# A change to a kernel

A Trainium2 kernel in Tile. Each change is traced through the code before it is run; then its result is given, and at the end why.

## The inputs

From the reference program:

~~~python
kernel_name = 'mk_adaln_ffn_d1_seqx_r4_4a0a41'
~~~

The reference program's inputs, by name, type and shape:

~~~text
x: float32 [2, 1024, 256]
cond_1024: float32 [2, 256]
L0_cond_Wx: float32 [256, 256]
L0_cond_Wh: float32 [256, 256]
L0_cond_b: float32 [256]
L0_ffn_gate_w: float32 [8, 256]
L0_ffn_wg: float32 [8, 1024, 256]
L0_ffn_wu: float32 [8, 1024, 256]
L0_ffn_wd: float32 [8, 256, 1024]
~~~

## The kernel

This version passes the check below. Parts that the changes do not touch are left out, as marked.

~~~python
from contextlib import ExitStack
import concourse.bass as bass
import concourse.tile as tile
from concourse import mybir
from concourse.bass import ds
from concourse._compat import with_exitstack
F32 = mybir.dt.float32
F32R = mybir.dt.float32r
F16 = mybir.dt.float16
I32 = mybir.dt.int32
U32 = mybir.dt.uint32
AF = mybir.ActivationFunctionType
ALU = mybir.AluOpType
AX = mybir.AxisListType
PSUM = bass.MemoryType.PSUM
DRAM = bass.MemoryType.DRAM
P = 128
D = 256
NT = 2048
L = 16
R = 16
E = 8
FF = 1024
# ... lines 24 to 37 stand in the diff
        self.tc, self.engine = tc, engine
    def __getattr__(self, name):
        f = getattr(self.engine, name)
        return lambda *a, **k: self.tc.keep_in_program_order(f(*a, **k))
@with_exitstack
def rnn_moe(ctx, tc, xT, xrows, h0T, Wx, Wh, b, gw, W, out):
    nc = tc.nc
    pe = tc.keep_in_program_order
    vec, act, pool = (InOrder(tc, e) for e in (nc.vector, nc.scalar, nc.gpsimd))
    cst = ctx.enter_context(tc.tile_pool(name="cst", bufs=1))
    dram = ctx.enter_context(tc.tile_pool(name="dram", bufs=1, space=DRAM))
    ov = ctx.enter_context(tc.tile_pool(name="ov", bufs=1))
# ... lines 50 to 52 left out
    ig = cst.tile([P, 2, P + E], F32, name="ig")
    ident = cst.tile([P, P], F32, name="ident")
    iota_i = cst.tile([P, P], I32, name="iota_i")
    iota_f = cst.tile([P, P], F32, name="iota_f")
    part_i = cst.tile([P, R], I32, name="part_i")
    tokp1 = cst.tile([P, R], F32, name="tokp1")
    iota16 = cst.tile([P, P], F16, name="iota16")
    trash = cst.tile([P, E * SPE // MT, MT], F32, name="trash").rearrange("p a b -> p (a b)")
    trash_i = cst.tile([P, E * SPE // MT, MT], I32, name="trash_i")
# ... lines 62 to 68 stand in the diff
    def constants(part):
        if part == 0:
            vec.tensor_copy(iota_f, iota_i)
            vec.tensor_copy(tokp1, part_i)
            vec.tensor_scalar(ident, iota_f, 1.0, tokp1[:, 0:1], ALU.add, ALU.is_equal)
        elif part == 1:
            vec.tensor_scalar(upper, iota_f, 1.0, tokp1[:, 0:1], ALU.add, ALU.is_gt)
            vec.tensor_copy(ig[:, 0, 0:P], ident)
            vec.tensor_copy(ig[:, 1, E : P + E], ident)
            vec.tensor_copy(iota16, iota_f)
        elif part == 2:
            vec.tensor_copy(trash, trash_i.rearrange("p a b -> p (a b)"))
# ... lines 81 to 89 stand in the diff
    gp = wctx.enter_context(tc.tile_pool(name="gp", bufs=13))
    rt = wctx.enter_context(tc.tile_pool(name="rt", bufs=2))
    pgu = wctx.enter_context(tc.tile_pool(name="pgu", bufs=4, space=PSUM))
    ptp = wctx.enter_context(tc.tile_pool(name="ptp", bufs=2, space=PSUM))
    py = wctx.enter_context(tc.tile_pool(name="py", bufs=1, space=PSUM))
    def pgu_tile():
        return pgu.tile([P, 512], F32, name="pgu_t", tag="pgu")
    def ptr_tile():
        return ptp.tile([P, 512], F32, name="ptr", tag="ptr")
    def y_tile(i):
        return py.tile([P, 512], F32, name=f"yb{i}")
    def raw_tile():
        return rawp.tile([P, 2048], F32, name="raw", tag="raw")
    def split_tiles():
        t = {}
        for nm in ("gu_g", "gu_u"):
            t[nm] = [wpool.tile([P, 2, FF], F32R, name=f"{nm}{i}", tag=f"{nm}{i}") for i in range(2)]
        t["d"] = [wpool.tile([P, NIC, D], F32R, name=f"wd{i}", tag=f"wd{i}") for i in range(2)]
        return t
    def flat(t):
        return t.rearrange("p a c -> p (a c)")
    NAMES = ("gu_g", "gu_u", "d")
    def split_piece(t, raws, n, eng):
        c, o = n // 2, n % 2 * 1024
        hi, lo = (flat(v)[:, o : o + 1024] for v in t[NAMES[c]])
        raw = raws[c][:, o : o + 1024]
        pe(nc.scalar.copy(hi, raw))
        pe(eng.tensor_tensor(lo, raw, hi.bitcast(F32), ALU.subtract))
# ... lines 118 to 125 stand in the diff
    def scatter_index(si, v, e_):
        vec.scalar_tensor_tensor(e_, v, 0.0, trash[:, 0 : v.shape[1]], ALU.is_equal, ALU.mult)
        vec.scalar_tensor_tensor(si, v, -1.0, e_, ALU.add, ALU.add)
    early = split_tiles()
    hall = [flat(t).bitcast(F32).rearrange("p (r c) -> p r c", r=R) for t in early["gu_g"]]
    xs = [flat(t).bitcast(F32) for t in early["gu_u"]]
    spare = [flat(t) for t in early["d"]]
    w_first = split_tiles()
    xp = wctx.enter_context(tc.tile_pool(name="xp", bufs=2))
    def token_parts(pool, n):
        return [pool.tile([P, 2, n * P], F32R, name=f"{nm}{n}") for nm in ("xhi", "xlo")]
    def transpose_tokens(x, tiles, which, ks, pt=None, engines=(nc.scalar, nc.vector)):
        n = len(ks) * len(which) * P
        pt = ptr_tile()[:, 0:n] if pt is None else pt[:, 0:n]
        pt = pt.rearrange("p (k i c) -> p k i c", k=len(ks), i=len(which))
        for m, k in enumerate(ks):
            for j, i in enumerate(which):
                pe(nc.tensor.transpose(pt[:, m, j, :], tiles[i][:, k * (P + E) : k * (P + E) + P], ident))
        c = slice(which[0] * P, (which[-1] + 1) * P)
        kk = slice(ks[0], ks[-1] + 1)
        pf = pt.rearrange("p k i c -> p k (i c)")
        hi, lo = (t[:, kk, c] for t in x)
        engines[0].copy(hi, pf)
        engines[1].tensor_tensor(lo, pf, hi.bitcast(F32), ALU.subtract)
# ... lines 150 to 152 left out
    rows2 = ov.tile([P, GRP * ROW], F32, name="rows2")
    wx = rp.tile([P, 2, D], F32, name="wx")
    wh = rp.tile([P, 2, D], F32, name="wh")
    bs = rp.tile([P, 2], F32, name="bs")
    h0 = rp.tile([P, 2, 2], F32, name="h0")
    zl = cst.tile([P, P], F32, name="zl")
    warm = rt.tile([P, 1], F32, name="warm")
    vec.memset(zl, 0.0)
    def load_x(eng, a, c):
        for k in range(2):
            eng.dma_start(xs[k][:, a:c], xT[k * P : (k + 1) * P, a:c])
# ... lines 164 to 177 left out
    def start_output():
        nc.sync.dma_start(out[0:NT, :], xrows)
        nc.sync.dma_start(out[NT : NT + MT * P, :], xrows[0 : MT * P, :])
    wh16 = rp.tile([P, 2, D], F16, name="wh16")
    wxs = [rp.tile([P, 2, D], F32R, name=f"wx{i}") for i in range(2)]
    xparts = [
        [spare[0][:, o + i * 512 : o + (i + 1) * 512].rearrange("p (k t) -> p k t", k=2) for i in range(2)]
        for o in (0, 1024)
    ]
    xw = [
        hidp.tile([P, 512], F32R, name=nm, tag=nm).bitcast(F32).rearrange("p (j i t) -> p j i t", j=2, i=2)
        for nm in ("hh", "hl")
        for _ in range(4)
    ]
    acc = [[pgu_tile()[:, 0:P] for j in range(2)] for a in range(2)]
    pos_ps = y_tile(0)[:, 0 : (GRP + 1) * E].rearrange("p (i e) -> p i e", e=E)
    inv_ps = y_tile(1)[:, 0:P]
# ... lines 195 to 198 left out
    for _ in range(2):
# ... lines 200 to 203 left out
    def x_first(i):
        r = S0 + i
        pt = ptr_tile()[:, 0 : 2 * P].rearrange("p (j t) -> p j t", j=2)
# ... lines 207 to 209 left out
        vec.tensor_tensor(xw[r // 2][:, :, i, :], pt, bs.unsqueeze(2).to_broadcast([P, 2, P]), ALU.add)
    def x_split(n, k, eng, low=pool):
# ... lines 212 to 214 left out
        (act.copy if eng is act else eng.tensor_copy)(hi, x)
        low.tensor_tensor(lo, x, hi.bitcast(F32), ALU.subtract)
    def x_product(n, j):
        m = order[n]
        pt = ptr_tile()[:, 0 : 2 * P]
        ops = [(wxs[a][:, k, j * P : (j + 1) * P], xparts[n % 2][c][:, k, :]) for k in range(2) for a, c in ((0, 0), (1, 0), (0, 1))]
        for i, (l, r) in enumerate(ops):
            pe(nc.tensor.matmul(pt, lhsT=l, rhs=r, start=(i == 0), stop=(i == len(ops) - 1)))
        return pt
    def x_store(n, j, pt):
        vec.tensor_scalar(xw[order[n]][:, j].rearrange("p i t -> p (i t)"), pt, bs[:, j : j + 1], None, ALU.add)
    def seed(s, fresh=None):
        sh = 3 - s // L
        r = s % L
        for j in range(2):
            to = bq(acc[s % 2][j])[:, :, sh:64]
            if j == 1 and fresh is not None:
                vec.tensor_scalar(to, bq(fresh[:, r % 2 * P : (r % 2 + 1) * P])[:, :, 0 : 64 - sh], bs[:, j : j + 1], None, ALU.add)
            else:
# ... lines 234 to 243 stand in the diff
    for g in range(R // GRP):
        o = (g % 2) * 4 * GRP * P
        gr = {"r0": g * GRP, "n": GRP}
        space = rows2 if g == 2 else xs[g % 3 % 2][:, 0 : GRP * ROW]
        gr["rows"] = space.rearrange("p (i c) -> p i c", c=ROW)
        gr["am"], gr["bv"] = (hot_space[:, o + c * 2 * GRP * P : o + (c + 1) * 2 * GRP * P].rearrange("p (i m) -> p i m", m=P) for c in range(2))
        groups.append(gr)
# ... lines 251 to 255 left out
        pt = ptr_tile()[:, 0:ROW]
# ... lines 257 to 264 left out
    def route_choice(gr):
        n = gr["n"]
        gr["oh"] = oh = rt.tile([P, n, 2, E], F32, name="oh")
        vec.tensor_tensor(
            oh,
            iota_f[:, 0:E].unsqueeze(1).unsqueeze(1).to_broadcast([P, n, 2, E]),
            gr["mi"][:, :, 0:2].unsqueeze(3).to_broadcast([P, n, 2, E]),
            ALU.is_equal,
        )
        vec.tensor_tensor(sel[:, gr["r0"] : gr["r0"] + n, :], oh[:, :, 0, :], oh[:, :, 1, :], ALU.add)
        gr["dl"] = dl = rt.tile([P, n], F32, name="dl")
        vec.tensor_tensor(dl, gr["mx"][:, :, 1], gr["mx"][:, :, 0], ALU.subtract)
    def rows_out(gr, cs):
        a, b = gr["r0"] * P, (gr["r0"] + gr["n"]) * P
        to = rows_e if b <= NA * P else rows_d
        for o, e in cs:
            nc.sync.dma_start(to[a:b, o:e].rearrange("(i p) c -> p i c", p=P), gr["rows"][:, :, o:e])
    def early_rows(g, eng):
        a, b = g * GRP * P, (g + 1) * GRP * P
        eng.dma_start(rows_d[a:b, :], rows_e[a:b, :])
# ... lines 285 to 287 left out
    def route_position(gr):
        n, r0 = gr["n"], gr["r0"]
        w = n + 1
        ops = [(ones16, base.unsqueeze(1).to_broadcast([P, w, E]), pos_ps), (upper, sel[:, r0 : r0 + n, :], pos_ps[:, 0:n, :])]
        for r in range(r0 + n):
            m = max(0, r - r0 + 1)
            ops.append((ones16, sel[:, r : r + 1, :].to_broadcast([P, w - m, E]), pos_ps[:, m:w, :]))
        for m, (l, x, o) in enumerate(ops):
# ... lines 296 to 298 left out
    def route_code(gr, between=iter(())):
# ... lines 300 to 302 left out
        next(rows)
        vec.tensor_tensor(tmp, gr["oh"], pos_ps[:, 0:n, :].unsqueeze(2).to_broadcast([P, n, 2, E]), ALU.mult)
        code = rt.tile([P, n, 2], F32, name="code")
        next(rows)
        vec.tensor_reduce(code, tmp, AX.X, ALU.add)
        next(rows)
        big = 1.5 * 2.0**23 * P
        vv = rt.tile([P, n, 2], F32, name="vv")
        vec.tensor_scalar(vv, code, 0.5 - P / 2, big, ALU.add, ALU.add)
        next(rows, None)
        gr["v"] = v = rt.tile([P, 2 * n], F32, name="v")
        vec.tensor_scalar(v, vv.rearrange("p i c -> p (i c)"), -big, 1.0 / P, ALU.add, ALU.mult)
        gr["m"] = m = rt.tile([P, 2 * n], F32, name="m")
        next(rows, None)
        vec.scalar_tensor_tensor(m, v, -float(P), code.rearrange("p i c -> p (i c)"), ALU.mult, ALU.add)
        if gr["r0"] + n == NA:
            vec.tensor_scalar(gap, pos_ps[:, n, 0:1], -1.0 / P, float(ET), ALU.mult, ALU.add)
            vec.tensor_scalar(base[:, 0:1], gap, 0.0, None, ALU.max)
    def route_onehot(gr, part, js=range(2 * GRP)):
        for j in js:
            if part == 0:
                r = gr["r0"] + j // 2
                vec.tensor_scalar(gr["bv"][:, j, :], iota16, gr["v"][:, j : j + 1], tokp1[:, r : r + 1], ALU.is_equal, ALU.mult)
            else:
                vec.tensor_scalar(gr["am"][:, j, :], iota16, gr["m"][:, j : j + 1], None, ALU.is_equal)
    def route_slots(gr, i):
        for c in range(2):
            first = gr["r0"] + i == 0 and c == 0
            last = gr["r0"] + i == R - 1 and c == 1
            pe(nc.tensor.matmul(inv_ps, lhsT=gr["am"][:, 2 * i + c, :], rhs=gr["bv"][:, 2 * i + c, :], start=first, stop=last, skip_group_check=True))
    def route_rows(gr, between):
        n, ex = gr["n"], gr["ex"]
        sm = rt.tile([P, n], F32, name="sm")
        vec.tensor_scalar(sm, ex, 1.0, None, ALU.add)
        yield
        pr = rt.tile([P, n, 2], F32, name="pr")
        vec.reciprocal(pr[:, :, 0], sm)
        yield
        vec.tensor_tensor(pr[:, :, 1], ex, pr[:, :, 0], ALU.mult)
        ohp = rt.tile([P, n, 2, E], F32, name="ohp")
        pool.tensor_tensor(ohp, gr["oh"], pr.unsqueeze(3).to_broadcast([P, n, 2, E]), ALU.mult)
        pool.tensor_tensor(gr["rows"][:, :, P : P + E], ohp[:, :, 0, :], ohp[:, :, 1, :], ALU.add)
        yield
        for f in between:
            f()
            yield
    def gather(idx, rows=rows_d):
        xg = gp.tile([P, ROW], F32, name="xg")
        nc.gpsimd.indirect_dma_start(
            out=xg, out_offset=None, in_=rows[:, :],
            in_offset=bass.IndirectOffsetOnAxis(ap=idx, axis=0),
        )
        return xg
    def scatter(idx, y):
        return nc.gpsimd.indirect_dma_start(
            out=out[:, :], out_offset=bass.IndirectOffsetOnAxis(ap=idx, axis=0),
            in_=y, in_offset=None, compute_op=ALU.add,
        )
    def early_slots():
        gather_index(gidx[:, 0:ET], inv_ps[:, 0:ET])
        vec.tensor_copy(inv_e, inv_ps[:, 0:ET])
        eq_e = rt.tile([P, ET], F32, name="eq_e")
        scatter_index(sidx[:, 0:ET], inv_e, eq_e)
        early_tiles.extend(gather(gidx[:, i : i + 1], rows_e) for i in range(ET))
    x4 = token_parts(xp, MT)
# ... lines 368 to 378 stand in the diff
        nc.sync.dma_start(first_raws[e][c], W[e][:, c * 2048 : (c + 1) * 2048])
    def first_weights(c, o):
        hi, lo = (flat(v) for v in w_first[NAMES[c]])
        raw = first_raws[0][c]
        cc = slice(o, o + 512)
        if c == 0:
            pool.tensor_copy(hi[:, cc], raw[:, cc])
        else:
            act.copy(hi[:, cc], raw[:, cc])
        (pool if c == 0 else vec).tensor_tensor(lo[:, cc], raw[:, cc], hi[:, cc].bitcast(F32), ALU.subtract)
    todo = {}
    def at(step, f, *args):
        todo.setdefault(step, []).append(lambda: f(*args))
    def run(step):
        for t in sorted(t for t in todo if t <= step):
            for f in todo.pop(t):
                f()
    for c in range(3):
        at(16 + c, first_load, 0, c)
        at(36 + 4 * c, first_load, 1, c)
# ... lines 399 to 404 stand in the diff
            at(r + 49, route_tile, gr, r)
            at(min(r + 50, 64), route_max, gr, r)
        if g == R // GRP - 1:
            before = groups[g - 1]
            at(64, route_choice, gr)
            at(64.1, route_exp, gr)
            at(64.1, act.activation, warm, zl[:, 0:1], AF.Silu)
            at(64, rows_out, gr, ((0, P), (P + E, ROW)))
            at(64.12, route_position, gr)
            at(64.12, route_onehot, before, 0, range(4))
            at(64.12, route_code, gr, iter([lambda j=j: route_onehot(before, 0, range(j, j + 2)) for j in (4, 6)]))
            at(64.12, rows_out, gr, ((P, P + E),))
            at(64.3, route_onehot, before, 1)
            at(65.15, route_onehot, gr, 0)
            at(65.3, route_onehot, gr, 1)
            for i in range(gr["n"]):
                at(67.6, route_slots, before, i)
            for i in range(gr["n"]):
                at(68.1, route_slots, gr, i)
            continue
        at(t0 + 1, route_choice, gr)
        at(t0 + (1.5, 1.5, 1.9)[g], route_exp, gr)
        at(t0 + (2, 2, 2.5)[g], route_position, gr)
        at(t0 + (2, 2, 2.5)[g], route_code, gr)
        at(t0 + 1.5, rows_out, gr, ((0, P), (P + E, ROW)))
        at(t0 + (2, 2, 2.5)[g], rows_out, gr, ((P, P + E),))
        if g == 2:
            continue
        at(t0 + 3, route_onehot, gr, 0)
        at((t0 + 4, t0 + 3)[g], route_onehot, gr, 1)
        for i in range(gr["n"]):
            at(t0 + (6, 4.9)[g], route_slots, gr, i)
    at(60.95, early_slots)
    at(64, early_turn, 0)
    at(64, early_turn, 1)
    at(56, early_rows, 0, nc.sync)
    at(64.9, early_rows, 1, act)
    at(68.15, all_slots)
# ... lines 443 to 450 left out
    vec.tensor_copy(flat(wxs[0]), flat(wx))
    vec.tensor_tensor(flat(wxs[1]), flat(wx), flat(wxs[0]).bitcast(F32), ALU.subtract)
# ... lines 453 to 460 left out
    for s in range(S0, 64):
        if s > S0:
            blocks = [(0, 0), (1, 0), (0, 1), (1, 1)] if s % 2 == 0 else [(0, 0), (0, 1), (1, 0), (1, 1)]
            w = wh16 if s < S16 else wh
            for i, (j, k) in enumerate(blocks):
# ... lines 466 to 475 left out
        elif s < S16:
            pt = ptr_tile()[:, 0:P]
            for _ in range(2):
# ... lines 479 to 484 left out
        elif s >= 48:
# ... lines 486 to 502 left out
            for k in range(2):
                x_split(2, k, act)
        n = (s - S0 + 6) // 2
        if n < R // 2:
            x_split(n, (s - S0) % 2, act)
        run(s)
    df = ov.tile([P, 2, 2, 63], F32, name="df")
# ... lines 510 to 562 stand in the diff
        def products(lhs_rhs, pt=None, terms=((0, 0), (1, 0), (0, 1)), first=True):
            if pt is None:
                pt = pgu_tile()
            for i, j in terms:
                for n, (a, b) in enumerate(lhs_rhs):
                    pe(nc.tensor.matmul(
                        pt, lhsT=a[i], rhs=b[j],
                        start=(first and i + j + n == 0), stop=(j == 1 and n == len(lhs_rhs) - 1), skip_group_check=True))
            return pt
        def gated(pg, pu):
            g = hidp.tile([P, 512], F32, name="g", bufs=2)[:, 0 : pg.shape[1]]
            nc.scalar.activation(g, pg, AF.Silu)
            nc.vector.tensor_tensor(g, g, pu, ALU.mult)
            return g
# ... lines 577 to 649 stand in the diff
                    else:
                        pg, pu = (products(ab, p, ((0, 0), (1, 0)), ab is pairs[0]) for ab, p in zip(pairs, pt))
                        between()
                        for ab, p in zip(pairs, (pg, pu)):
                            products(ab, p, ((0, 1),))
                else:
                    c = slice(s * 512, (s + 1) * 512)
                    a = slice(0, P)
                    pg, pu = (products([(pick(x, k, a), pick(w[nm], k, c)) for k in range(2)]) for nm in NAMES[:2])
                u.hid[s] = pg, pu
            def gate(u, s):
                u.hid[s] = gated(*u.hid[s])
                if u.main:
                    u.hid[s] = halves(u.hid[s])
            def middle(u, s):
                if not u.main:
                    pt = ptr_tile()
                    for i in range(4):
                        c = slice(i * P, (i + 1) * P)
                        pe(nc.tensor.transpose(pt[:, c], u.hid[s][:, c], ident))
                    u.hid[s] = halves(pt)
            def back(u, s, which=range(4)):
                if s == 0:
                    ys = [t.rearrange("p (m d) -> p m d", d=D) for t in u.banks()]
# ... lines 674 to 723 stand in the diff
            run(64 + n + 0.15)
# ... lines 725 to 796 stand in the diff
        stepwise(tc, xT, xrows, h0T, Wx, Wh, b, W, out, ig, iota_f)
@with_exitstack
def stepwise(ctx, tc, xT, xrows, h0T, Wx, Wh, b, W, out, ig, iota_f):
    nc = tc.nc
    fp = ctx.enter_context(tc.tile_pool(name="fp", bufs=1))
    fw = ctx.enter_context(tc.tile_pool(name="fw", bufs=2))
    pa = ctx.enter_context(tc.tile_pool(name="pa", bufs=2, space=PSUM))
    xs = fp.tile([P, 2, NT], F32, name="fxs")
    wx = fp.tile([P, 2, D], F32, name="fwx")
    wh = fp.tile([P, 2, D], F32, name="fwh")
# ... lines 807 to 810 left out
    yacc = fp.tile([P, R, D], F32, name="fyacc")
# ... lines 812 to 817 left out
    for j in range(2):
        for g in range(4):
# ... lines 820 to 822 left out
            nc.vector.tensor_scalar(xw[:, j, 4 * g : 4 * g + 4].rearrange("p r b q -> p (r b q)"), pt, bs[:, j : j + 1], None, ALU.add)
    with tc.For_i(0, 64, 1) as q:
        xq = fw.tile([P, 2, R, 2], F32, name="fxq")
        nc.vector.tensor_copy(xq, xw[:, :, :, :, ds(q, 1)].rearrange("p j r b o -> p j r (b o)"))
        for r in range(R):
# ... lines 828 to 832 left out
            nc.vector.tensor_tensor(pre, pt, xq[:, :, r, :], ALU.add)
            nc.scalar.activation(hs[:, :, r, :], pre, AF.Tanh)
        nc.vector.tensor_copy(hall[:, :, :, :, ds(q, 1)].rearrange("p j r b o -> p j r (b o)"), hs)
    hv = hall.rearrange("p k r b q -> p k (r b q)")
    comb = fp.tile([P, R, E], F32, name="fcomb")
    for r in range(R):
        lg = fw.tile([P, E], F32, name="flg")
        pt = pa.tile([P, E], F32, name="fpl")
# ... lines 841 to 850 left out
        nc.vector.tensor_tensor(pr[:, 2:3], mx[:, 1:2], mx[:, 0:1], ALU.subtract)
        nc.scalar.activation(pr[:, 3:4], pr[:, 2:3], AF.Exp)
        nc.vector.tensor_scalar(pr[:, 2:3], pr[:, 3:4], 1.0, None, ALU.add)
        nc.vector.reciprocal(pr[:, 0:1], pr[:, 2:3])
        nc.vector.tensor_tensor(pr[:, 1:2], pr[:, 3:4], pr[:, 0:1], ALU.mult)
        oh = fw.tile([P, 2, E], F32, name="foh")
        for c in range(2):
            nc.vector.tensor_scalar(oh[:, c, :], iota_f[:, 0:E], mif[:, c : c + 1], pr[:, c : c + 1], ALU.is_equal, ALU.mult)
        nc.vector.tensor_tensor(comb[:, r, :], oh[:, 0, :], oh[:, 1, :], ALU.add)
    ec = fp.tile([P, 1], F32, name="fec")
    nc.vector.memset(ec, -1.0)
    with tc.For_i(0, E, 1) as e:
        w = fp.tile([P, 3 * NT], F32, name="fw_e")
        nc.sync.dma_start(w, W[ds(e, 1)].rearrange("a p c -> p (a c)"))
        nc.vector.tensor_scalar(ec, ec, 1.0, None, ALU.add)
        ohe = fw.tile([P, E], F32, name="fohe")
        nc.vector.tensor_scalar(ohe, iota_f[:, 0:E], ec, None, ALU.is_equal)
        cw = fw.tile([P, R, E], F32, name="fcw")
        nc.vector.tensor_tensor(cw, comb, ohe.unsqueeze(1).to_broadcast([P, R, E]), ALU.mult)
        ce = fw.tile([P, R], F32, name="fce")
        nc.vector.tensor_reduce(ce, cw, AX.X, ALU.add)
        for g in range(4):
            hid = fw.tile([P, NIC, 512], F32, name="fhid")
            for ic in range(NIC):
                gu = []
                for m in range(2):
                    pt = pa.tile([P, 512], F32, name="fpt")
                    for k in range(2):
                        o = m * 2 * FF + k * FF + ic * P
# ... lines 880 to 892 left out
def kernel(x, cond_1024, L0_cond_Wx, L0_cond_Wh, L0_cond_b, L0_ffn_gate_w, L0_ffn_wg, L0_ffn_wu, L0_ffn_wd):
# ... lines 894 to 902 left out
    ins = {
# ... lines 904 to 914 left out
    for name in _INS:
        a = _np.ascontiguousarray(ins[name])
        arrays[f"in_{name}_dram"] = a
        args.append(nc.dram_tensor(f"in_{name}_dram", a.shape, _mybir.dt.from_np(a.dtype), kind="ExternalInput").ap())
# ... lines 919 to 924 left out
~~~

## The check

Each version is built for the chip and then run in the instruction-level simulator with its race detector on. The run must end, and the outputs must be finite and agree with the reference within bounds. A version can fail by a data race, a semaphore race, a deadlock, NaN or inf, wrong values, a read of memory that it has not written, or a refusal by the build. The simulator fills memory that was never written with NaN and refuses most reads of bytes that still belong to an earlier tile. Tile gives a tile its slot at its first write; tiles of one tag take their slots in the order in which the code first writes them, while other ready work may be reordered; a deadlock over slots is found when the kernel is built.

## Change 1, to the kernel above

~~~diff
--- before.py
+++ after.py
@@ -24,14 +24,14 @@
 NIC = FF // P
 SPE = NT // P
 MT = 4
-KO = 3
+CAPS = (640, 608, 544, 480, 480, 480)
+FIRST = 2
 ROW = D + E
 S0 = 8
 S16 = 28
 GRP = 4
 NA = 8
 ET = 2
-PIECES = (3, 5, 7, 9, 11, 13)
 TOL = 2.0**-18
 class InOrder:
     def __init__(self, tc, engine):
@@ -62,7 +62,8 @@
     upper = cst.tile([P, P], F16, name="upper")
     ones16 = cst.tile([P, P], F16, name="ones16")
     base = cst.tile([P, E], F16, name="base")
-    last = cst.tile([P, E, SPE - MT], F32, name="last")
+    keyc = cst.tile([P, E], F32, name="keyc")
+    most = cst.tile([P, E, SPE], F32, name="most")
     nc.gpsimd.iota(iota_i, pattern=[[1, P]], base=0, channel_multiplier=0)
     nc.gpsimd.iota(part_i, pattern=[[P, R]], base=1, channel_multiplier=1)
     nc.gpsimd.iota(trash_i, pattern=[[0, E * SPE // MT], [P, MT]], base=NT + 1, channel_multiplier=1)
@@ -81,9 +82,16 @@
             vec.memset(ones16, 1.0)
             vec.tensor_scalar(base, iota_f[:, 0:E], float(SPE), None, ALU.mult)
         else:
-            v = last.rearrange("p e t -> p (e t)")
-            vec.tensor_scalar(v, iota_f[:, 0 : E * (SPE - MT)], float(P), float(MT * P), ALU.mult, ALU.add)
-            vec.scalar_tensor_tensor(last, iota_f[:, 0:E].unsqueeze(2).to_broadcast([P, E, SPE - MT]), float(MT * P), last, ALU.mult, ALU.add)
+            vec.tensor_scalar(keyc, iota_f[:, 0:E], FIRST - 0.5, 2.0**17, ALU.is_lt, ALU.mult)
+            vec.scalar_tensor_tensor(keyc, iota_f[:, 0:E], float(8 * P * SPE + 1), keyc, ALU.mult, ALU.add)
+    def thresholds():
+        pool.tensor_scalar(most, iota_f[:, 0:SPE].unsqueeze(1).to_broadcast([P, E, SPE]), float(P), None, ALU.mult)
+        caps = CAPS + (MT * P,) * FIRST
+        for cap in dict.fromkeys(caps):
+            k, n, full = caps.index(cap), caps.count(cap), cap // P
+            pool.memset(most[:, k : k + n, 0:full], 2.0**20)
+            if cap % P:
+                pool.memset(most[:, k : k + n, full : full + 1], float(cap))
     wpool = wctx.enter_context(tc.tile_pool(name="wpool", bufs=2))
     rawp = wctx.enter_context(tc.tile_pool(name="rawp", bufs=3))
     hidp = wctx.enter_context(tc.tile_pool(name="hidp", bufs=4))
@@ -118,8 +126,8 @@
     inv = cst.tile([P, P], F32, name="inv")
     gidx = cst.tile([P, P], I32, name="gidx")
     sidx = cst.tile([P, P], I32, name="sidx")
-    flags = cst.tile([P, 3], F32, name="flags")
-    flags_i = cst.tile([P, 3], I32, name="flags_i")
+    flags = cst.tile([P, 2], F32, name="flags")
+    flags_i = cst.tile([P, 2], I32, name="flags_i")
     inv_e = cst.tile([P, ET], F32, name="inv_e")
     def gather_index(gi, v):
         vec.tensor_scalar(gi, v, -1.0, 0.0, ALU.add, ALU.max)
@@ -234,10 +242,22 @@
                 copy = act.copy if j == 1 and s >= 50 else vec.tensor_copy
                 copy(to, bq(xw[r // 2][:, j, r % 2, :])[:, :, 0 : 64 - sh])
     early_tiles, late_tiles = [], []
-    NV = SPE - MT
-    valid = ov.tile([P, E, NV], F32, name="valid")
+    NO = len(CAPS)
+    NS = -(-max(CAPS) // P)
+    valid = ov.tile([P, E, SPE], F32, name="valid")
+    key = ov.tile([P, E], F32, name="key")
+    cnt = ov.tile([P, E], F32, name="cnt")
+    ohk = ov.tile([P, E, E], F32, name="ohk")
+    place = ov.tile([P, E, E], F32, name="place")
+    rk = ov.tile([P, E], F32, name="rk")
+    eid = ov.tile([P, E], F32, name="eid")
+    eid_i = ov.tile([P, E], I32, name="eid_i")
+    slot5 = ov.tile([P, NO, NS, E], F32, name="slot5")
+    slots = ov.tile([P, NO * NS], F32, name="slots")
+    gi5 = ov.tile([P, NO * NS], I32, name="gi5")
+    si5 = ov.tile([P, NO * NS], I32, name="si5")
     gap = ov.tile([P, 1], F32, name="gap")
-    eq = ov.tile([P, P - ET], F32, name="eq")
+    eq = ov.tile([P, NO * NS], F32, name="eq")
     sel = ov.tile([P, R, E], F16, name="sel")
     hot_space = spare[1].bitcast(F16)
     groups = []
@@ -368,11 +388,39 @@
     def early_turn(i):
         transpose_tokens(x4, early_tiles, [i], [0, 1], pgu_tile(), (act, vec))
     def all_slots():
-        gather_index(gidx[:, ET:P], inv_ps[:, ET:P])
+        n = SPE * (FIRST - 1) + MT
+        gather_index(gidx[:, ET:n], inv_ps[:, ET:n])
         vec.tensor_copy(inv, inv_ps)
         late_tiles.extend(gather(gidx[:, i : i + 1]) for i in range(ET, MT))
-        vec.tensor_tensor(valid, pos_ps[:, GRP, :].unsqueeze(2).to_broadcast([P, E, NV]), last, ALU.is_gt)
-        scatter_index(sidx[:, ET:P], inv[:, ET:P], eq)
+        vec.scalar_tensor_tensor(key, pos_ps[:, GRP, :], 8.0, keyc, ALU.mult, ALU.subtract)
+        vec.scalar_tensor_tensor(cnt, iota_f[:, 0:E], -float(P * SPE), pos_ps[:, GRP, :], ALU.mult, ALU.add)
+        scatter_index(sidx[:, ET:n], inv[:, ET:n], eq[:, 0 : n - ET])
+    def expert_order():
+        row = lambda t: t.unsqueeze(1).to_broadcast([P, E, E])
+        col = lambda t: t.unsqueeze(2).to_broadcast([P, E, E])
+        vec.tensor_tensor(place, row(key), col(key), ALU.is_gt)
+        vec.tensor_reduce(rk, place, AX.X, ALU.add)
+        vec.tensor_tensor(ohk, row(rk), col(iota_f[:, 0:E]), ALU.is_equal)
+        yield
+        vec.tensor_tensor(place, ohk, row(iota_f[:, 0:E]), ALU.mult)
+        vec.tensor_reduce(eid, place, AX.X, ALU.add)
+        vec.tensor_copy(eid_i, eid)
+        yield
+        vec.tensor_tensor(place, ohk, row(cnt), ALU.mult)
+        vec.tensor_reduce(cnt, place, AX.X, ALU.add)
+        vec.tensor_tensor(valid, cnt.unsqueeze(2).to_broadcast([P, E, SPE]), most, ALU.is_gt)
+        yield
+        sh = [P, NO, NS, E]
+        of = inv.rearrange("p (e j) -> p j e", e=E)[:, 0:NS, :]
+        vec.tensor_tensor(slot5, of.unsqueeze(1).to_broadcast(sh), ohk[:, 0:NO, :].unsqueeze(2).to_broadcast(sh), ALU.mult)
+        vec.tensor_reduce(slots.rearrange("p (k j) -> p k j", k=NO), slot5, AX.X, ALU.add)
+        yield
+        sv = slots.rearrange("p (k j) -> p k j", k=NO)
+        vec.scalar_tensor_tensor(sv, valid[:, 0:NO, 0:NS], 0.0, sv, ALU.is_equal, ALU.mult)
+        gather_index(gi5, slots)
+        scatter_index(si5, slots, eq)
+        yield
+        vec.tensor_reduce(flags[:, 1:2], valid, AX.XY, ALU.add)
     first_raws = [{}, {}]
     def first_load(e, c):
         first_raws[e][c] = raw_tile()
@@ -399,6 +447,7 @@
         for o in range(4):
             at((22, 29, 37)[c] + 2 * o, first_weights, c, 512 * o)
     at(28, start_output)
+    at(40, thresholds)
     for g, gr in enumerate(groups):
         t0 = 48 + gr["r0"] + gr["n"]
         for r in range(gr["r0"], gr["r0"] + gr["n"]):
@@ -510,53 +559,43 @@
     for k in range(2):
         vec.tensor_tensor(df[:, k], inj[47][0][:, k, :, 1:64], bq(hall[k][:, L - 1, :])[:, :, 0:63], ALU.subtract)
     c1.close()
-    rank = ov.tile([P, E, NV], F32, name="rank")
-    one = ov.tile([P, E, NV], F32, name="one")
     okm = ov.tile([P, 1], F32, name="okm")
     okh = ov.tile([P, 1], F16, name="okh")
     def starts_flag(ps):
         pe(nc.tensor.matmul(ps, lhsT=ones16, rhs=okh, start=True, stop=True))
         vec.tensor_scalar(flags[:, 0:1], ps, P - 0.5, None, ALU.is_lt)
+        vec.tensor_copy(flags_i, flags)
     def starts_check():
         vec.tensor_tensor(df, df, df, ALU.mult)
         vec.tensor_scalar(df, df, TOL * TOL, None, ALU.is_le)
         vec.tensor_reduce(okm, df, AX.XYZ, ALU.min)
         vec.tensor_copy(okh, okm)
-    def rank_tables():
-        vec.memset(one, 1.0)
-        vec.tensor_tensor_scan(flat(rank), flat(one), flat(valid), 0.0, ALU.mult, ALU.add)
-        for c in range(2):
-            vec.tensor_scalar(flags[:, 1 + c : 2 + c], rank[:, E - 1, NV - 1 : NV], -float(KO + c), 0.0, ALU.add, ALU.max)
-        vec.tensor_copy(flags_i, flags)
-    def extra_tables(pool, kth, n):
-        sh = [P, n, E, NV]
-        bc = lambda t: t.unsqueeze(1).to_broadcast(sh)
-        hit = pool.tile(sh, F32, name="hit")
-        scr = pool.tile(sh, F32, name="scr")
-        oinv = pool.tile([P, n], F32, name="oinv")
-        oe = pool.tile([P, n], F32, name="oe")
-        oeq = pool.tile([P, n], F32, name="oeq")
-        oe_i = pool.tile([P, n], I32, name="oe_i")
-        gi = pool.tile([P, n], I32, name="ogidx")
-        si = pool.tile([P, n], I32, name="osidx")
-        oh = pool.tile([P, n, E], F32, name="ooh")
-        vec.tensor_tensor(hit, bc(rank), kth.unsqueeze(2).unsqueeze(2).to_broadcast(sh), ALU.is_equal)
-        yield
-        vec.tensor_tensor(hit, hit, bc(valid), ALU.mult)
-        yield
-        vec.tensor_tensor(scr, hit, bc(inv.rearrange("p (e j) -> p e j", e=E)[:, :, MT:SPE]), ALU.mult)
-        yield
-        vec.tensor_reduce(oinv, scr, AX.XY, ALU.add)
-        yield
-        vec.tensor_tensor(scr, hit, iota_f[:, 0:E].unsqueeze(1).unsqueeze(3).to_broadcast(sh), ALU.mult)
-        yield
-        vec.tensor_reduce(oe, scr, AX.XY, ALU.add)
+    def loop_tile(pool, rank, kth):
+        hit = pool.tile([P, E, SPE], F32, name="hit")
+        ht = pool.tile([P, SPE], F32, name="ht")
+        hk = pool.tile([P, E], F32, name="hk")
+        he = pool.tile([P, E, E], F32, name="he")
+        oh = pool.tile([P, E], F32, name="ooh")
+        oe = pool.tile([P, 1], F32, name="oe")
+        oe_i = pool.tile([P, 1], I32, name="oe_i")
+        oinv = pool.tile([P, 1], F32, name="oinv")
+        oeq = pool.tile([P, 1], F32, name="oeq")
+        gi = pool.tile([P, 1], I32, name="ogidx")
+        si = pool.tile([P, 1], I32, name="osidx")
+        vec.scalar_tensor_tensor(hit, rank, kth, valid, ALU.is_equal, ALU.mult)
+        vec.tensor_reduce(hk, hit, AX.X, ALU.add)
+        vec.tensor_reduce(ht, hit.rearrange("p k j -> p j k"), AX.X, ALU.add)
+        vec.tensor_tensor(he, ohk, hk.unsqueeze(2).to_broadcast([P, E, E]), ALU.mult)
+        vec.tensor_reduce(oh, he.rearrange("p k e -> p e k"), AX.X, ALU.add)
+        vec.tensor_tensor(hk, oh, iota_f[:, 0:E], ALU.mult)
+        vec.tensor_reduce(oe, hk, AX.X, ALU.add)
         vec.tensor_copy(oe_i, oe)
-        yield
+        vec.tensor_tensor(hit, inv.rearrange("p (e j) -> p e j", e=E), oh.unsqueeze(2).to_broadcast([P, E, SPE]), ALU.mult)
+        vec.tensor_tensor(hit, hit, ht.unsqueeze(1).to_broadcast([P, E, SPE]), ALU.mult)
+        vec.tensor_reduce(oinv, hit, AX.XY, ALU.add)
         gather_index(gi, oinv)
         scatter_index(si, oinv, oeq)
-        vec.tensor_tensor(oh, iota_f[:, 0:E].unsqueeze(1).to_broadcast([P, n, E]), oe.unsqueeze(2).to_broadcast([P, n, E]), ALU.is_equal)
-        yield gi, si, oe_i, oh
+        return gi, si, oe_i, oh
     with ExitStack() as c2:
         yp = c2.enter_context(tc.tile_pool(name="yp", bufs=4))
         exp_ = c2.enter_context(tc.tile_pool(name="extra", bufs=2))
@@ -577,73 +616,86 @@
         def halves(src):
             n = src.shape[1]
             hh = hidp.tile([P, 512], F32R, name="hh")
-            hl = hidp.tile([P, 512], F32R, name="hl") if n == 512 else hh[:, n : 2 * n]
+            hl = hidp.tile([P, 512], F32R, name="hl")[:, 0:n] if 2 * n > 512 else hh[:, n : 2 * n]
             hh = hh[:, 0:n]
             nc.scalar.copy(hh, src)
             nc.vector.tensor_tensor(hl, src, hh.bitcast(F32), ALU.subtract)
             return hh, hl
         def pick(ts, k, c):
             return [t[:, k, c] for t in ts]
+        class Job:
+            def __init__(j, e=None, k=None, ids=None):
+                j.e, j.k, j.ids = e, k, ids
+                j.w, j.raws = None, {}
+            def load(j, c):
+                if c == 0:
+                    if j.e is not None:
+                        j.src = W[j.e]
+                    else:
+                        e = nc.values_load(j.ids, engines=[mybir.EngineType.SP], min_val=0, max_val=E - 1)
+                        j.src = W[ds(e, 1)].rearrange("a p c -> p (a c)")
+                j.raws[c] = raw_tile()
+                nc.sync.dma_start(j.raws[c], j.src[:, c * 2048 : (c + 1) * 2048])
+            def piece(j, n, eng, after=None):
+                if n == 0:
+                    j.w = split_tiles()
+                split_piece(j.w, j.raws, n, eng)
+                if after is not None and n % 2 == 1:
+                    after.load(n // 2)
         class Unit:
-            def __init__(u, e=None, t0=0, nt=MT, tiles=None, tab=None, k=0):
-                u.main = e is not None
+            def __init__(u, job, t0=0, cols=0, tiles=None, tab=None):
+                u.job, u.tab, u.main = job, tab, cols > 0
                 u.tiles = [] if tiles is None else tiles
-                u.e, u.tab, u.k = e, tab, k
-                u.t0, u.nt = (t0, nt) if u.main else (0, 1)
+                u.t0, u.cols, u.nt = t0, cols or P, max(1, -(-cols // P))
+                u.width = [min(P, u.cols - i * P) for i in range(u.nt)]
                 u.steps = NIC if u.main else 2
-                u.hid, u.w, u.x, u.added = {}, None, None, []
-                u.banks = lambda: [y_tile(i) for i in range(2 if u.nt == MT else 1)]
+                u.hid, u.x, u.added = {}, None, []
+                u.banks = lambda: [y_tile(i) for i in range(1 if u.nt <= 2 else 2)]
             def gather(u):
                 if u.main:
-                    sl = [slice(u.e * SPE + i, u.e * SPE + i + 1) for i in range(u.t0, u.t0 + u.nt)]
-                    u.idx = [sidx[:, c] for c in sl]
+                    e, k = u.job.e, u.job.k
+                    o, gi, si = (e * SPE, gidx, sidx) if k is None else (k * NS, gi5, si5)
+                    sl = [slice(o + i, o + i + 1) for i in range(u.t0, u.t0 + u.nt)]
+                    u.idx = [si[:, c] for c in sl]
                     if not u.tiles:
-                        u.tiles.extend(gather(gidx[:, c]) for c in sl)
-                    u.comb = [t[:, P + u.e : P + u.e + 1] for t in u.tiles]
+                        u.tiles.extend(gather(gi[:, c]) for c in sl)
+                    if k is None:
+                        u.comb = [t[:, P + e : P + e + 1] for t in u.tiles]
                     return
                 gi, si = u.tab[:2]
-                u.idx = [si[:, u.k : u.k + 1]]
-                u.tiles = [gather(gi[:, u.k : u.k + 1])]
-            def load(u, c):
-                if c == 0:
-                    u.raws = {}
-                    if u.main:
-                        u.src = W[u.e]
-                    else:
-                        e = nc.values_load(u.tab[2][0:1, u.k : u.k + 1], engines=[mybir.EngineType.SP], min_val=0, max_val=E - 1)
-                        u.src = W[ds(e, 1)].rearrange("a p c -> p (a c)")
-                u.raws[c] = raw_tile()
-                nc.sync.dma_start(u.raws[c], u.src[:, c * 2048 : (c + 1) * 2048])
-            def piece(u, n, eng, after=None):
-                if n == 0:
-                    u.w = split_tiles()
-                split_piece(u.w, u.raws, n, eng)
-                if after is not None and n % 2 == 1:
-                    after.load(n // 2)
+                u.idx = [si]
+                u.tiles = [gather(gi)]
+            def weigh(u, oh):
+                t = exp_.tile([P, MT, E], F32, name="cmt")
+                for i, x in enumerate(u.tiles):
+                    pe(nc.vector.tensor_tensor(t[:, i, :], x[:, P : P + E], oh, ALU.mult))
+                cm = exp_.tile([P, MT], F32, name="cm")
+                pe(nc.vector.tensor_reduce(cm[:, 0 : u.nt], t[:, 0 : u.nt, :], AX.X, ALU.add))
+                u.comb = [cm[:, i : i + 1] for i in range(u.nt)]
             def turn(u):
                 if u.x is None:
-                    u.x = token_parts(xp if u.main else exp_, u.nt)
-                if u.nt < MT:
-                    for i in range(u.nt):
-                        transpose_tokens(u.x, u.tiles, [i], [0, 1])
+                    u.x = token_parts(xp, MT) if u.main else token_parts(exp_, 1)
+                if u.nt == 2:
+                    transpose_tokens(u.x, u.tiles, range(2), [0, 1])
+                elif u.nt == 1:
+                    transpose_tokens(u.x, u.tiles, [0], [0, 1])
                 else:
                     for k in range(2):
                         transpose_tokens(u.x, u.tiles, range(u.nt), [k])
                 if not u.main:
-                    t = exp_.tile([P, E], F32, name="cmt")
-                    pe(nc.vector.tensor_tensor(t, u.tiles[0][:, P : P + E], u.tab[3][:, u.k, :], ALU.mult))
-                    cm = exp_.tile([P, 1], F32, name="cm")
-                    pe(nc.vector.tensor_reduce(cm, t, AX.X, ALU.add))
-                    u.comb = [cm]
+                    u.weigh(u.tab[3])
+                elif u.job.k is not None:
+                    u.weigh(ohk[:, u.job.k, :])
             def front(u, s, between=None):
-                w, x = u.w, u.x
+                w, x = u.job.w, u.x
                 if u.main:
                     c = slice(s * P, (s + 1) * P)
-                    n = u.nt * P
-                    pt = [None, None]
-                    if n == 256:
+                    n = u.cols
+                    if 2 * n <= 512:
                         t = pgu_tile()
                         pt = [t[:, 0:n], t[:, n : 2 * n]]
+                    else:
+                        pt = [pgu_tile()[:, 0:n] for _ in range(2)]
                     pairs = [[(pick(w[nm], k, c), pick(x, k, slice(0, n))) for k in range(2)] for nm in NAMES[:2]]
                     if between is None:
                         pg, pu = (products(ab, p) for ab, p in zip(pairs, pt))
@@ -674,50 +726,59 @@
                     per = -(-u.nt // len(ys))
                     u.y = [(ys[i // per][:, i % per, :], i % per == 0) for i in range(u.nt)]
                 h = u.hid[s]
-                wd = u.w["d"]
+                wd = u.job.w["d"]
                 for i in range(u.nt if u.main else 4):
                     if i not in which:
                         continue
                     ic, m = (s, i) if u.main else (4 * s + i, 0)
                     yt, first = u.y[m]
+                    w = u.width[m]
                     for n, (a, b) in enumerate(((0, 0), (0, 1), (1, 0))):
                         pe(nc.tensor.matmul(
-                            yt, lhsT=h[a][:, i * P : (i + 1) * P], rhs=wd[b][:, ic, :],
+                            yt[0:w, :], lhsT=h[a][:, i * P : i * P + w], rhs=wd[b][:, ic, :],
                             start=(ic == 0 and first and n == 0), stop=(ic == NIC - 1 and n == 2), skip_group_check=True))
                 if s == u.steps - 1:
                     for i in range(u.nt):
                         if i not in which:
                             continue
-                        y = yp.tile([P, D], F32, name="y")
-                        nc.scalar.activation(y, u.y[i][0], AF.Copy, scale=u.comb[i])
-                        ins = scatter(u.idx[i], y).ins
+                        w = u.width[i]
+                        y = yp.tile([P, D], F32, name="y")[0:w, :]
+                        nc.scalar.activation(y, u.y[i][0][0:w, :], AF.Copy, scale=u.comb[i][0:w, :])
+                        ins = scatter(u.idx[i][0:w, :], y).ins
                         for o in u.added:
                             tc.declare_no_dep(ins, o, reason="a unit's tiles add to different rows")
                         u.added.append(ins)
-        tables = extra_tables(ov, iota_f[:, 1 : KO + 2], KO + 1)
-        units = [Unit(e=0, nt=ET, tiles=early_tiles), Unit(e=0, t0=ET, nt=MT - ET, tiles=late_tiles)]
+        jobs = [Job(e=e) for e in range(FIRST)] + [Job(k=k, ids=eid_i[0:1, k : k + 1]) for k in range(NO)]
+        units = [Unit(jobs[0], cols=ET * P, tiles=early_tiles), Unit(jobs[0], t0=ET, cols=(MT - ET) * P, tiles=late_tiles)]
         units[0].gather()
         units[0].banks = lambda: [pgu_tile()]
-        units[0].w = units[1].w = w_first
+        jobs[0].w = w_first
+        jobs[1].raws = first_raws[1]
         for i in range(2):
             units[i].x = [t[:, :, i * ET * P : (i + 1) * ET * P] for t in x4]
-        for e in range(1, E):
-            units.append(Unit(e=e))
-            if E - 1 - KO <= e < E - 1:
-                units.append(Unit(k=e - (E - 1 - KO)))
-        units[2].raws = first_raws[1]
+        units.append(Unit(jobs[1], cols=MT * P))
+        for k, cap in enumerate(CAPS):
+            cut = 2 * P if cap > MT * P else 0
+            if cut:
+                units.append(Unit(jobs[FIRST + k], cols=cut))
+            units.append(Unit(jobs[FIRST + k], t0=cut // P, cols=cap - cut))
         units[-1].banks = lambda: [y_tile(0), ptr_tile(), y_tile(1), ptr_tile()]
         steps = [(i, s) for i, u in enumerate(units) for s in range(u.steps)]
-        spare = Unit(k=KO)
-        units.append(spare)
         done = []
-        ahead = 2
-        def piece(i, n, eng):
-            units[i].piece(n, eng, units[i + 1] if i + 1 < len(units) else None)
+        split_at = {}
+        for j, job in enumerate(jobs[1:]):
+            two = sum(u.job is jobs[j] for u in units) > 1
+            for n, m in enumerate((3, 5, 7, 9, 11, 13) if two else (2, 3, 4, 5, 7)):
+                split_at[j, m] = j + 1, n
+            if not two:
+                split_at[j + 1, 2 if j + 2 < len(jobs) and sum(u.job is job for u in units) > 1 else 1] = j + 1, 5
+        order_ops = expert_order()
         run(64)
         for n in range(len(steps)):
             i, s = steps[n]
             u = units[i]
+            j = jobs.index(u.job)
+            m = s + (NIC if i and units[i - 1].job is u.job else 0)
             if n == 0:
                 run(64.1)
             u.front(s, (lambda: run(64.12)) if n == 0 else None)
@@ -725,72 +786,58 @@
             u.gate(s)
             done.append((u, s))
             run(64 + n + 0.3)
-            if n == 16:
+            if 6 <= n < 12:
+                next(order_ops, None)
+            elif n == 16:
                 starts_check()
             elif n == 20:
+                next(order_ops, None)
                 starts_flag(ptr_tile()[:, 0:1])
-                rank_tables()
-            elif 22 <= n < 29:
-                tab = next(tables)
-                for v in units:
-                    v.tab = tab
-            if n in PIECES:
-                piece(2, PIECES.index(n), nc.vector)
-            if s < 2 and i > 2:
-                piece(i, 4 + s, nc.vector if u.main else nc.gpsimd)
+            if (j, m) in split_at:
+                to, p = split_at.pop((j, m))
+                jobs[to].piece(p, nc.vector, jobs[to + 1] if to + 1 < len(jobs) else None)
             if i + 1 < len(units):
-                if u.main and s == 2 and i > 0:
-                    while ahead < len(units) and ahead <= i + 2 and (ahead == i + 1 or not units[i + 1].main):
-                        units[ahead].gather()
-                        ahead += 1
-                if u.main and 2 <= s < 6 and i > 1:
-                    piece(i + 1, s - 2, nc.vector)
-                if not u.main:
-                    piece(i + 1, 2 * s, nc.vector)
-                    piece(i + 1, 2 * s + 1, nc.vector)
-                if units[i + 1] is not spare and ((u.main and s == 6) or (not u.main and s == 0)):
+                if s == 2 and i > 0:
+                    units[i + 1].gather()
+                if s == 6:
                     if i == 0:
                         units[1].gather()
                     units[i + 1].turn()
-            if 1 <= n <= len(steps):
-                u, s = done[n - 1]
-                u.middle(s)
             if 2 <= n < len(steps) - 2:
-                u, s = done[n - 2]
-                u.back(s)
+                v, t = done[n - 2]
+                v.back(t)
             run(64 + n + 0.6)
+        assert not split_at
         s = NIC - 4
         for i, which in ((s, range(4)), (s + 1, (0,)), (s + 2, (0,)), (s + 1, (1,)), (s + 3, (0,)), (s + 2, (1,)), (s + 3, (1,))):
             u.back(i, which)
         for t in (2, 3):
             for i in range(s + 1, NIC):
                 u.back(i, (t,))
-        spare.piece(4, nc.vector)
-        spare.piece(5, nc.vector)
-        def alone(u):
-            u.turn()
-            for s in range(2):
-                u.front(s)
-                u.gate(s)
-            for s in range(2):
-                u.middle(s)
-                u.back(s)
         kc = ov.tile([P, 1], F32, name="kc")
-        nc.vector.memset(kc, float(KO + 1))
-        more = nc.values_load(flags_i[0:1, 1:2], min_val=0, max_val=E * NV)
+        rank = ov.tile([P, E, SPE], F32, name="rank")
+        more = nc.values_load(flags_i[0:1, 1:2], min_val=0, max_val=E * SPE)
         with tc.If(more > 0):
-            alone(spare)
-            rest = nc.values_load(flags_i[0:1, 2:3], min_val=0, max_val=E * NV)
-            with tc.For_i(0, rest, 1):
+            nc.vector.memset(kc, 0.0)
+            nc.vector.memset(most, 1.0)
+            nc.vector.tensor_tensor_scan(flat(rank), flat(most), flat(valid), 0.0, ALU.mult, ALU.add)
+            with tc.For_i(0, more, 1):
                 nc.vector.tensor_scalar(kc, kc, 1.0, None, ALU.add)
-                *_, tab = extra_tables(exp_, kc, 1)
-                u = Unit(tab=tab)
+                tab = loop_tile(exp_, rank, kc)
+                job = Job(ids=tab[2][0:1, 0:1])
+                u = Unit(job, tab=tab)
                 u.gather()
                 for c in range(3):
-                    u.load(c)
+                    job.load(c)
                 for n in range(6):
-                    u.piece(n, nc.vector)
-                alone(u)
+                    job.piece(n, nc.vector)
+                u.turn()
+                for s in range(2):
+                    u.front(s)
+                    u.gate(s)
+                for s in range(2):
+                    u.middle(s)
+                    u.back(s)
     wctx.close()
     redo = nc.values_load(flags_i[0:1, 0:1], min_val=0, max_val=1)
     with tc.If(redo > 0):
~~~

### Trace

1. The diff, in order.
   - Constants: `CAPS`, `FIRST = 2` replace `KO` and `PIECES`.
   - Tables: `keyc` [P,8], `most` [P,8,16] replace `last`; `thresholds()` fills `most` on GpSimd.
   - `flags`, `flags_i` shrink to two columns.
   - New `ov` tiles: `key`, `cnt`, `ohk`, `place`, `rk`, `eid`, `eid_i`, `slot5`, `slots`, `gi5`, `si5`; `valid` widens to 16 slots and `eq` is 30 wide.
   - `all_slots` writes only columns 2 to 19 of `gidx` and `sidx`, and now also `key` and `cnt`; `expert_order` is a generator that ranks experts.
   - `at(40, thresholds)`.
   - `loop_tile` replaces `extra_tables`.
   - `Job` takes weight loads and splits out of `Unit`; `load` may read an expert id from `eid_i`.
   - Units have `cols` not a multiple of 128; matmul outputs and scatters take `w` partitions.
   - The main loop schedules splits through `split_at`, ordering through `next(order_ops, None)`; the tail loop is rebuilt.

2. Ranking arithmetic. `base` is 16e, summed by `ones16` over 128 partitions to 2048e, so `pos_ps[:, GRP, :]` is 2048e plus the count. Then `key` = 8·(2048e+count) − e·16385 − 2^17·[e<2] = 8·count − e, minus 131072 for experts 0 and 1. All keys differ, and counts up to 2048 give at most 16384, so experts 0 and 1 always take ranks 6 and 7. `place[a,b]` = key[b] > key[a], and its X sum is the rank of a. `ohk[k,e]` = (rk[e]==k). `cnt` = count after subtracting 2048e. This closes.

3. Thresholds. `caps` is (640,608,544,480,480,480,512,512). For 608: `full` = 4, slots 0 to 3 get 2^20, slot 4 gets 608. For 640: five slots get 2^20, slot 5 keeps 640. For 480: three slots, then 480 at slot 3, and slot 4 keeps 512. With `valid[k,j]` = cnt > most, an overflowing partial slot is zeroed in `slots` by `is_equal, mult` and left to the loop. No tile is done twice. `most` is written at step 40, when `iota_f` has been made by `constants(0)`; the call lines are left out.

4. Scatter rows. Does a unit's `declare_no_dep` cover repeated trash rows? Trash columns repeat every four. A unit takes two to four consecutive columns: 2+3 for caps 640, 608 and 544, four for 480. So the columns differ modulo 4, and trash rows are distinct within a unit. Separate units keep Tile's own dependencies.

5. `expert_order` by hand. It has five `yield`s, so six segments. `if 6 <= n < 12: next(order_ops, None)` runs segment 1 at n=6 (`place`, `rk`, `ohk`), segment 2 at n=7 (`eid`, `vec.tensor_copy(eid_i, eid)`), segment 3 at n=8 (`valid`), segment 4 at n=9 (`slots`), segment 5 at n=10 (`gi5`, `si5`), and segment 6 at n=11 (`flags[:, 1:2]`). Its inputs `key`, `cnt` and `inv` come from `at(68.15, all_slots)`, run by `run(64 + n + 0.15)` at n=4; `most`, `iota_f` and `trash` are written earlier. So every input of the generator is written before it. `gi5` is first read when unit 3 gathers, at s=2 of unit 2, n=18. `flags_i` is copied at n=20, after n=11. Those close.

6. Who reads `eid_i` first? `jobs` is [Job(e=0), Job(e=1), Job(k=0, ids=eid_i[0:1,0:1]), ...]. For `jobs[1:]`, j=0, job 0 has two units, so `two` is true and `(3, 5, 7, 9, 11, 13)` gives `split_at[0,3]` = (1,0), `split_at[0,5]` = (1,1), `split_at[0,7]` = (1,2), and so on.

7. Trips. n=3: i=0, s=3, j=0, m=3, so `jobs[1].piece(0, nc.vector, jobs[2])`; 0 % 2 is 0, so nothing is loaded. n=5: i=0, s=5. `m = s + (NIC if i and ...)` has i=0, so m=5. The pop gives (1,1) and `jobs[1].piece(1, nc.vector, jobs[2])`. There `after is not None and n % 2 == 1` holds, so `after.load(0)` runs on job 2. Its `j.e` is None, so `nc.values_load(j.ids, engines=[SP], min_val=0, max_val=E - 1)` reads `eid_i[0:1, 0:1]` at n=5.

8. Could an earlier line have written `eid_i`? Its only writer in the diff is `vec.tensor_copy(eid_i, eid)`, in segment 2 at n=7. At n=5 the test `6 <= n` is false, and the generator body has not begun, since calling `expert_order()` runs nothing. Before the change the same position loaded `W[u.e]` with a constant e, which needed no table. Can the scheduler move the read later? Dependencies follow the traced order: a read traced before the write gives the write a wait on the read, not the reverse. So the SP register load meets bytes that nobody wrote. `eid_i` is an `ov` tile of its own with bufs=1, and the simulator fills it with NaN; the id would also lie outside 0 to 7.

9. Remaining places. Later jobs: job 3's load is triggered by job 2's piece 1, during unit 2, n=16 onward (unit 2 has keys m=2,3,4,5,7 or its two-unit form), after n=7. So only job 2's id is read too early. Loads c=1 and c=2 of job 2, at n=9 and n=13, reuse `j.src`, whose register already holds the bad value.

10. PSUM and widths. For n=352, `2 * n <= 512` fails and two `pgu_tile()` are taken; for 256, one tile is split in halves, as before. `yt[0:w, :]` with w=96 writes partitions 0 to 95 and `scale=u.comb[i][0:w,:]` matches. For a 32-wide last tile the output covers partitions 0 to 31, starting at a quadrant boundary. Two m-tiles share a y bank with `first` only on the even one; the Trainium skill's PSUM page says `first_mm` clears the bits of the bank over the quadrants written, and the even tile is never narrower than the odd one, so the clear covers it.

11. Weighing. The widths, ranks and trash rows hold. The read of `eid_i` at n=5 ahead of its only write at n=7 is certain on every schedule, comes in the main path rather than under an `If`, and is met early. The forecast is a refused read of never-written memory; a refusal of that same read while building is the nearest alternative.

Verdict before the run: it reads memory that it has not written, or goes out of bounds (chance of passing: 5 in 100).

### Result

The version read memory that it had not written, or went out of bounds.

~~~text
RuntimeError: Attempt to read data for sbuf tensor eid_i_202 (id: 63) accessed memory that's uninitialized
~~~

## Trying a fix

Steps 6 to 8 found this fault: the `eid_i_202` of the message is the tile `eid_i`, read for `jobs[2]` at n=5, two trips before its only write at n=7. A repair must run two segments after `all_slots` (n=4) and before that load.

~~~diff
--- before.py
+++ after.py
@@ -787,5 +787,5 @@
             done.append((u, s))
             run(64 + n + 0.3)
-            if 6 <= n < 12:
+            if 4 <= n < 10:
                 next(order_ops, None)
             elif n == 16:
~~~

At n=4 `all_slots` runs before segment 1; at n=5 segment 2 writes `eid_i` before `split_at` reaches `after.load(0)`. The six segments end at n=9, so the tables precede the gather at n=18 and the flag copy at n=20. No tile or byte is added. The register loads, partial-width scatters and computed weight addresses now run for the first time and could hide another fault, but their shapes and order agree by hand. Chance of passing: 84 in 100.

The patched version passed the check.

The run confirms that the write at n=5 comes before the load, and no further fault shows on the check's inputs; the patched version was not run on a chip. The patch cures the fault and keeps the whole change, with only the six ordering segments two steps earlier. "now run for the first time" is too wide: the kernel before the change already used `nc.values_load` and `W[ds(e, 1)]`.

## Why change 1 failed

The rule, from the message and the order in the code: a read traced ahead of its tile's only write gets no wait on that write, so the write must be traced first. Before the change the main unit loaded at this position used `W[u.e]` with a constant expert, so no table had to be ready. The fault is not the simulator's alone: by the code, `j.src` is chosen from that value, so on a chip job 2 would load weights by whatever bytes `eid_i` held before its write.

The trace in hindsight. The forecast was right, and steps 6 to 8 decided it; recounted, they hold, as do n=9 and n=13 in step 9.

Step 2 is false in "base is 16e": `vec.tensor_scalar(base[:, 0:1], gap, 0.0, None, ALU.max)` rewrites column 0 at group 1, so expert 0's entry is its count plus 128·max(gap, 0). Its ranks survive.

Step 10's "`first` only on the even one" fails for the last unit: four banks, four tiles, `per` = 1, so every tile is first.

Step 3 leaned on left-out call lines. The patched version shows no fault in the widths and trash rows, for the simulator and the check's inputs. Whether those inputs exceed a cap is not printed, so the run does not show that a threshold was passed or that `loop_tile` under `with tc.If(more > 0):` ran.

To carry over. When a constant index becomes a value that the kernel computes, find the earliest step that reads it, which may be a prefetch such as a load hung on another job's piece, and see that the step that writes it is traced first.
